# A change to a kernel

A Trainium2 kernel in Tile for eight cores. Each change is traced through the code before it is run; then its result is given, and at the end why.

## The inputs

From the reference program:

~~~python
kernel_name = 'mk_xattn_seq_d1_seqx_r4_64a91f'
~~~

The reference program's inputs, by name, type and shape, before any split over the cores:

~~~text
x: bfloat16 [16, 112, 320]
ctx_2048: bfloat16 [16, 375, 512]
fside_S_0: bfloat16 [112]
L0_xattn_W_q: bfloat16 [320, 320]
L0_xattn_W_k: bfloat16 [512, 320]
L0_xattn_W_v: bfloat16 [512, 320]
L0_xattn_W_k_ip: bfloat16 [512, 320]
L0_xattn_W_v_ip: bfloat16 [512, 320]
L0_xattn_W_out: bfloat16 [320, 320]
L0_xattn_b_out: bfloat16 [320]
~~~

## The kernel

This version passes the check below.

~~~python
from contextlib import ExitStack
from concourse import mybir
from concourse.bass import ds
from concourse.bass_primitives import MemoryType
from concourse.libnrt import (
    PhysicalAddress,
    get_dma_mask_from_physical,
    logical_to_physical_core_id,
)
F32 = mybir.dt.float32
BF = mybir.dt.bfloat16
ACT = mybir.ActivationFunctionType
ALU = mybir.AluOpType
AX = mybir.AxisListType
ET = mybir.EngineType
S, C, E, H, DH, T, NIP = 112, 320, 512, 20, 16, 371, 4
TB = 124
NT = (124, 124, 123)
VW_ = 21
CH = 4
CW = CH * S
CS = (128, 128, 64)
CP = 384
LSC = 2.0 ** 20
ZLO, ZHI = 2.0 ** -12, 2.0 ** 24
HC = C // 2
GROUPS = [list(range(8))]
def input_shard_spec():
    b8 = ("core_a", "core_b", "hbm")
    return {"x": (b8, None, None), "ctx_2048": (b8, None, None)}
def kernel(tc, ins, outs):
    nc = tc.nc
    x, ctx, fside = ins["x"], ins["ctx_2048"], ins["fside_S_0"]
    W = {k: ins["L0_xattn_" + k] for k in ("W_q", "W_k", "W_v", "W_k_ip", "W_v_ip", "W_out", "b_out")}
    out = outs[0]
    PE, V, A, G, SP = nc.tensor, nc.vector, nc.scalar, nc.gpsimd, nc.sync
    with ExitStack() as st:
        sb = st.enter_context(tc.sbuf_pool(name="sb", bufs=1))
        ps_s = st.enter_context(tc.psum_pool(name="ps_s", bufs=2))
        ps_y = st.enter_context(tc.psum_pool(name="ps_y", bufs=4))
        def t(shape, dt, name):
            return sb.tile(shape, dt, name=name)
        def bank(kind, shape, dt=F32):
            return {"s": ps_s, "y": ps_y}[kind].tile(shape, dt, name=kind)
        cx = [t([TB, 3, E], BF, f"cx{b}") for b in range(2)]
        ip_sb = t([8, E], BF, "ip_sb")
        wk = t([128, 4, C], BF, "wk")
        wv = t([128, 4, C + 8], BF, "wv")
        wki = t([128, 4, CP], BF, "wki")
        wvi = t([128, 4, CP], BF, "wvi")
        wq = t([128, 3, CP], BF, "wq")
        wo = t([128, 3, C], BF, "wo")
        x_sb = t([S, 2, CP], BF, "x_sb")
        fs_b = t([S, 1], BF, "fs_b")
        fs = t([S, 1], F32, "fs")
        wz = t([128, 512], BF, "wz")
        ident = t([128, 128], BF, "ident")
        m8 = t([128, 8], F32, "m8")
        m2 = t([128, 2], F32, "m2")
        sel = t([128, CH, CH], BF, "sel")
        NPT, NPR = 4, 3
        PT = [t([TB, 3, CW + 16], BF, f"PT{i}") for i in range(NPT)]
        PR = [t([TB, 3, CW + 16], BF, f"PR{i}") for i in range(NPR)]
        kT = [t([128, 3, 3 * TB + 4], BF, f"kT{b}") for b in range(2)]
        qb = [t([128, 3, 2, S], BF, f"qb{b}") for b in range(2)]
        va = [t([TB, 3, H, VW_], BF, f"va{b}") for b in range(2)]
        gat = [t([S, 7, C], BF, f"gat{b}") for b in range(2)]
        cT = [t([128, 4, 3 * TB], BF, f"cT{b}") for b in range(2)]
        U = [[t([TB, 3 * TB], BF, f"U{b}{i}") for i in range(3)] for b in range(2)]
        xT = t([128, 3, 2 * S], BF, "xT")
        qT = t([128, 3, 2 * S], BF, "qT")
        ipn = t([8, E], BF, "ipn")
        sq = t([8, E], F32, "sq")
        n2 = t([8, 1], F32, "n2")
        ipT = t([128, 4, 8], BF, "ipT")
        bdk = t([128, 3, 2, 8, 4], BF, "bdk")
        bdv = t([128, 3, 2, 8, 4], BF, "bdv")
        RW = CH * VW_ + CH
        rs = t([S, 10, RW], F32, "rs")
        w = [t([S, H], F32, f"w{b}") for b in range(2)]
        ez = [t([S, H], F32, f"ez{b}") for b in range(2)]
        rz = [t([S, H], F32, f"rz{b}") for b in range(2)]
        at = [t([S, CP // DH, DH], BF, f"at{b}") for b in range(2)]
        aT = [t([128, 3, S], BF, f"aT{b}") for b in range(2)]
        aip = t([S, 2, 80], F32, "aip")
        VWt = [t([97, C], BF, f"VW{b}") for b in range(2)]
        pbT = [t([97, S], BF, f"pbT{b}") for b in range(2)]
        zc = t([S, 10, CH], F32, "zc")
        zi = t([S, 10, CH], BF, "zi")
        zn = t([1, 10 * CH], F32, "zn")
        zs = t([1, 1], F32, "zs")
        ones = t([S, 128], BF, "ones")
        mr = t([S, CH], F32, "mr")
        pf = t([S, CH, T], BF, "pf")
        pts = t([TB, CH, 3, S], BF, "pts")
        kst = t([DH, CH, T + 1], BF, "kst")
        qst = t([DH, CH, S], BF, "qst")
        cxs = t([TB, 2, 3, E], BF, "cxs")
        vas = t([TB, 2, 3, H, VW_], BF, "vas")
        sqs = t([S, E], BF, "sqs")
        nst = t([S, CH], F32, "nst")
        pbx = t([80, S], BF, "pbx")
        nq = t([S, 10, CH], F32, "nq")
        dr = st.enter_context(tc.tile_pool(name="dr", bufs=1, space=MemoryType.DRAM))
        kd = dr.tile([2 * C, T + 1], BF, name="kd")
        qd = dr.tile([2 * C, S], BF, name="qd")
        osb = [t([S, C], BF, f"osb{b}") for b in range(2)]
        oview = out.rearrange("(r b) s c -> b s r c", b=2)
        def w512(w):
            return w[:, :].rearrange("(k p) c -> p k c", p=128)
        R = {}
        held = {}
        def setup():
            cv = [ctx[b, 0:372, :].rearrange("(p j) e -> p j e", j=3) for b in range(2)]
            A.preload_act_table_set("natural_log_exp_and_others")
            V.memset(x_sb[:, :, C:].bitcast(F32), 0.0)
            V.memset(wz[:], 0.0)
            V.memset(wq[:, :, C:].bitcast(F32), 0.0)
            V.memset(wq[64:128, 2, 0:C].bitcast(F32), 0.0)
            V.memset(wvi[:, :, C:].bitcast(F32), 0.0)
            V.memset(wo[64:128, 2, :].bitcast(F32), 0.0)
            for b in range(2):
                V.memset(at[b][:, H:, :].bitcast(F32), 0.0)
            SP.dma_start(out=cx[0][:, 0, :], in_=cv[0][:, 0, :])
            SP.dma_start(out=cx[0][:, 1:3, :], in_=cv[0][:, 1:3, :])
            SP.dma_start(out=x_sb[:, 0, 0:C], in_=x[0, :, :])
            SP.dma_start(out=wq[:, 0:2, 0:C], in_=W["W_q"][0:256, :].rearrange("(k p) c -> p k c", p=128))
            SP.dma_start(out=wq[0:64, 2, 0:C], in_=W["W_q"][256:320, :])
            for b in range(2):
                SP.dma_start(out=ip_sb[4 * b:4 * b + 4, :], in_=ctx[b, 371:375, :])
            SP.dma_start(out=wk[:], in_=w512(W["W_k"]))
            SP.dma_start(out=x_sb[:, 1, 0:C], in_=x[1, :, :])
            SP.dma_start(out=wv[:, :, 0:C], in_=w512(W["W_v"]))
            SP.dma_start(out=cx[1][:], in_=cv[1])
            SP.dma_start(out=wki[:, :, 0:C], in_=w512(W["W_k_ip"]))
            SP.dma_start(out=wvi[:, :, 0:C], in_=w512(W["W_v_ip"]))
            SP.dma_start(out=wo[:, 0:2, :], in_=W["W_out"][0:256, :].rearrange("(k p) c -> p k c", p=128))
            SP.dma_start(out=wo[0:64, 2, :], in_=W["W_out"][256:320, :])
            pz = bank("y", [128, 512])
            for _ in range(4):
                PE.matmul(pz[:], lhsT=wz[:, 0:128], rhs=wz[:], start=True, stop=True)
            G.memset(ident[:], 1.0)
            G.affine_select(out=ident[:], in_=ident[:], pattern=[[-1, 128]], compare_op=ALU.is_equal,
                            fill=0.0, base=0, channel_multiplier=1)
            G.memset(m8[:], DH ** -0.5)
            G.affine_select(out=m8[:], in_=m8[:], pattern=[[-16, 8]], compare_op=ALU.is_ge,
                            fill=0.0, base=0, channel_multiplier=1)
            G.affine_select(out=m8[:], in_=m8[:], pattern=[[16, 8]], compare_op=ALU.is_ge,
                            fill=0.0, base=15, channel_multiplier=-1)
            V.tensor_reduce(out=m2[:], in_=m8[:].rearrange("p (k s) -> p s k", s=2), axis=AX.X, op=ALU.add)
            G.dma_start(out=fs_b[:], in_=fside[:].unsqueeze(1))
            for b in range(2):
                G.memset(VWt[b][64:96, :].bitcast(F32), 0.0)
                G.memset(pbT[b][64:96, :].bitcast(F32), 0.0)
                G.memset(pbT[b][96:97, :], 1.0)
                G.dma_start(out=VWt[b][96:97, :], in_=W["b_out"][:].unsqueeze(0))
            for p_ in PT + PR:
                G.memset(p_[:, :, CW:CW + 16], 0.0)
            for b in range(2):
                G.memset(va[b][:, :, :, 16:17], 1.0)
                G.memset(kT[b][:, :, 3 * TB:], 0.0)
            G.memset(ones[:], 1.0)
            G.memset(sel[:], 0.0)
            G.memset(sel[:].rearrange("p a b -> p (a b)")[:, 0:CH * CH:CH + 1], 1.0)
            held["cc"] = st.enter_context(tc.collective(replica_groups=GROUPS, shared_outs=[g[:] for g in gat], sems=3))
            G.tensor_copy(out=fs[:], in_=fs_b[:])
        def ctr_half(b, pc, half, js=(0, 1, 2)):
            for j in js:
                for k in (2 * half, 2 * half + 1):
                    PE.transpose(pc[half][:, k % 2, j * TB:(j + 1) * TB], cx[b][:, j, 128 * k:128 * (k + 1)], ident[0:TB, 0:TB])
        def cev(b, pc, half, eng):
            (V.tensor_copy if eng is V else A.copy)(out=cT[b][:, 2 * half:2 * half + 2, :], in_=pc[half][:])
        def xtrans(b, kind="y"):
            bs = slice(b * S, (b + 1) * S)
            px = bank(kind, [128, 3, S], BF)
            for k in range(3):
                PE.transpose(px[:, k, :], x_sb[:, b, 128 * k:128 * (k + 1)], ident[0:S, 0:S])
            V.tensor_copy(out=xT[:, :, bs], in_=px[:])
        def qproj(b, kind="y"):
            bs = slice(b * S, (b + 1) * S)
            pq = bank(kind, [128, 3, S])
            for i in range(3):
                c0 = 192 if (b, i) == (1, 2) else 128 * i
                for k in range(3):
                    PE.matmul(pq[:, i, :], lhsT=wq[:, k, c0:c0 + 128], rhs=xT[:, k, bs], start=k == 0, stop=k == 2)
            A.copy(out=qT[:, :, bs], in_=pq[:])
        def qblk(b, eng, i0, i1):
            bs = slice(b * S, (b + 1) * S)
            r, m = (slice(64 * b, 64 * b + 64) if i0 == 2 else slice(0, 128)), i1 - i0
            n = r.stop - r.start
            eng.tensor_tensor(out=qb[b][r, i0:i1], in0=qT[r, i0:i1, bs].unsqueeze(2).broadcast_to([n, m, 2, S]),
                              in1=m2[r, :].unsqueeze(1).unsqueeze(3).broadcast_to([n, m, 2, S]), op=ALU.mult)
        def kproj2():
            pk = [bank("y", [128, 420])[:, 0:3 * TB] for _ in range(2)]
            for k in range(4):
                for b in range(2):
                    PE.matmul(pk[b][64 * b:64 * b + 64], lhsT=wk[:, k, 256:C], rhs=cT[b][:, k, :], start=k == 0, stop=k == 3)
            for b in range(2):
                A.copy(out=kT[b][64 * b:64 * b + 64, 2, 0:3 * TB], in_=pk[b][64 * b:64 * b + 64])
        def kproj(b, i, kind="y"):
            pk = bank(kind, [128, 420])[:, 0:3 * TB]
            for k in range(4):
                PE.matmul(pk[0:CS[i]], lhsT=wk[:, k, 128 * i:128 * i + CS[i]], rhs=cT[b][:, k, :], start=k == 0, stop=k == 3)
            A.copy(out=kT[b][0:CS[i], i, 0:3 * TB], in_=pk[0:CS[i]])
        def gram(b, i, kind="y"):
            pg = held["pg", b, i] = bank(kind, [TB, 3 * TB])
            for k in range(4):
                PE.matmul(pg[:, i * TB:], lhsT=cT[b][:, k, i * TB:(i + 1) * TB], rhs=cT[b][:, k, i * TB:], start=k == 0, stop=k == 3)
        def gevac(b, i):
            pg = held["pg", b, i]
            V.tensor_copy(out=U[b][i][:, i * TB:(i + 1) * TB], in_=pg[:, i * TB:(i + 1) * TB])
            if i < 2:
                A.mul(out=U[b][i][:, (i + 1) * TB:], in_=pg[:, (i + 1) * TB:], mul=2.0)
        def gram_(b, i):
            gram(b, i)
            gevac(b, i)
        def vproj(b, j, kind="y"):
            pv = bank(kind, [TB, C + 8])
            for k in range(4):
                PE.matmul(pv[:], lhsT=cT[b][:, k, j * TB:(j + 1) * TB], rhs=wv[:, k, :], start=k == 0, stop=k == 3)
            A.copy(out=va[b][:, j, :, 0:16], in_=pv[:, 0:C].rearrange("p (h d) -> p h d", d=16))
            V.tensor_copy(out=va[b][:, j, :, 17:21], in_=pv[:, C + 4 * b:C + 4 * b + 4].unsqueeze(1).broadcast_to([TB, H, 4]))
        def ip_sq():
            A.activation(out=sq[:], in_=ip_sb[:], func=ACT.Square, accum_out=n2[:])
        def ip_ln():
            V.tensor_scalar(out=n2[:], in0=n2[:], scalar1=1e-24, scalar2=None, op0=ALU.max)
            A.activation(out=n2[:], in_=n2[:], func=ACT.Ln, scale=LSC)
            A.activation(out=n2[:], in_=n2[:], func=ACT.Exp, scale=-0.5)
        def ip_nrm():
            V.tensor_scalar(out=ipn[:], in0=ip_sb[:], scalar1=n2[:], scalar2=0.5 * LSC, op0=ALU.mult, op1=ALU.mult)
        def ip_trans(kind="y"):
            pt = bank(kind, [128, 8, 8], BF)
            for k in range(4):
                PE.transpose(pt[:, k, :], ip_sb[:, 128 * k:128 * (k + 1)], ident[0:8, 0:8])
                PE.transpose(pt[:, 4 + k, :], ipn[:, 128 * k:128 * (k + 1)], ident[0:8, 0:8])
            V.tensor_copy(out=wv[:, :, C:C + 8], in_=pt[:, 4:8, :])
            V.tensor_copy(out=ipT[:], in_=pt[:, 0:4, :])
        def ip_kv(wt, bd, kind="y"):
            pk = bank(kind, [128, 3, 2, 4])
            for i in range(3):
                for k in range(4):
                    PE.matmul(pk[:, i], lhsT=wt[:, k, 128 * i:128 * (i + 1)], rhs=ipT[:, k, :], start=k == 0, stop=k == 3)
            for i in range(3):
                nh = CS[i] // 16
                if i == 2 and bd is bdk:
                    m = m8[:].rearrange("p (b h) -> p b h", b=2)
                else:
                    m = m8[:, 0:nh].unsqueeze(1).broadcast_to([128, 2, nh])
                V.tensor_tensor(out=bd[:, i, :, 0:nh, :], in0=pk[:, i].unsqueeze(2).broadcast_to([128, 2, nh, 4]),
                                in1=m.unsqueeze(3).broadcast_to([128, 2, nh, 4]), op=ALU.mult)
        def ip_score(b, kind="y"):
            pa = bank(kind, [S, 80])
            for i in range(3):
                nh = CS[i] // 16
                PE.matmul(pa[:, 32 * i:32 * i + 4 * nh], lhsT=qT[:, i, b * S:(b + 1) * S], rhs=bdk[:, i, b, 0:nh, :], start=True, stop=True)
            V.tensor_copy(out=aip[:, b, :], in_=pa[:])
        def ip_vw(b, late=False, kind="y"):
            pw = bank(kind, [80, C])
            for i in range(3):
                nh = CS[i] // 16
                PE.matmul(pw[32 * i:32 * i + 4 * nh, :], lhsT=bdv[:, i, b, 0:nh, :], rhs=wo[:, i, :], start=True, stop=True)
            held["pw", b] = pw
            if not late:
                ip_vw_out(b)
        def ip_vw_out(b):
            A.mul(out=VWt[b][0:80, :], in_=held["pw", b][:], mul=DH ** 0.5)
        seq = [(0, c) for c in range(5)] + [(1, c) for c in range(4, -1, -1)]
        def row0(b, c):
            return 64 * b if c == 4 else 64 * (c % 2)
        def score(ns, js):
            tiles = {n: bank("s", [128, 2, 512]) for n in ns}
            for j in js:
                o = (j - js[0]) * 2 * S
                for n in ns:
                    b, c = seq[n]
                    for p in range(2):
                        r = row0(b, c) + 32 * p
                        PE.matmul(tiles[n][:, p, o:o + 2 * S], lhsT=kT[b][r:r + 32, c // 2, j * TB:j * TB + 128],
                                  rhs=qb[b][r:r + 32, c // 2, :, :], start=True, stop=True)
            for n in ns:
                for j in js:
                    o = (j - js[0]) * 2 * S
                    A.activation(out=PT[n % NPT][0:NT[j], j, 0:CW].rearrange("p (a f) -> p a f", a=2),
                                 in_=tiles[n][0:NT[j], :, o:o + 2 * S], func=ACT.Exp)
        def score_last(pairs):
            tiles = [bank("s", [128, 2, 512]) for _ in range(2)]
            for q, ns in enumerate(pairs):
                for p in range(2):
                    for n, t_ in zip(ns, tiles):
                        b, c = seq[n]
                        r = row0(b, c) + 32 * p
                        PE.matmul(t_[:, p, q * 2 * S:(q + 1) * 2 * S], lhsT=kT[b][r:r + 32, c // 2, 2 * TB:2 * TB + 128],
                                  rhs=qb[b][r:r + 32, c // 2, :, :], start=True, stop=True)
            for q, ns in enumerate(pairs):
                for n, t_ in zip(ns, tiles):
                    A.activation(out=PT[n % NPT][0:NT[2], 2, 0:CW].rearrange("p (a f) -> p a f", a=2),
                                 in_=t_[0:NT[2], :, q * 2 * S:(q + 1) * 2 * S], func=ACT.Exp)
        def ymul(n, j, kind="y", cuts=(0, CW)):
            b, c = seq[n]
            P_, Q_ = PT[n % NPT], PR[n % NPR]
            for f0, f1 in zip(cuts, cuts[1:]):
                y_ = bank(kind, [128, 512])
                for i2 in range(j + 1):
                    PE.matmul(y_[0:NT[j], f0:f1], lhsT=U[b][i2][0:NT[i2], j * TB:j * TB + NT[j]],
                              rhs=P_[0:NT[i2], i2, f0:f1], start=i2 == 0, stop=i2 == j)
                V.tensor_tensor(out=Q_[0:NT[j], j, f0:f1], in0=y_[0:NT[j], f0:f1], in1=P_[0:NT[j], j, f0:f1], op=ALU.mult)
        def pv(r, n):
            b, c = seq[n]
            for hh in range(CH):
                for j in range(3):
                    PE.matmul(r[:, hh * VW_:(hh + 1) * VW_], lhsT=PT[n % NPT][0:NT[j], j, hh * S:hh * S + 128],
                              rhs=va[b][0:NT[j], j, CH * c + hh, :], start=j == 0, stop=j == 2)
        NSQ = (1, 2, 3, 4, 6, 7, 8)
        def pv_nsq(n, kind="y"):
            b, c = seq[n]
            r = bank(kind, [128, RW])
            pv(r, n)
            if n in NSQ:
                nsq(r[:, CH * VW_:], n - 1, (0, 2) if n == 7 else (0,))
            m = RW if n in NSQ else CH * VW_
            A.copy(out=rs[:, 5 * b + c, 0:m], in_=r[0:S, 0:m])
            return r
        def presum(n):
            Q_ = PR[n % NPR]
            G.tensor_tensor(out=Q_[:, 0, 0:CW], in0=Q_[:, 0, 0:CW], in1=Q_[:, 1, 0:CW], op=ALU.add)
            if n != 6:
                G.tensor_tensor(out=Q_[0:NT[2], 0, 0:CW], in0=Q_[0:NT[2], 0, 0:CW], in1=Q_[0:NT[2], 2, 0:CW], op=ALU.add)
        def nsq(q, n, js, first=True, last=True):
            for j in js:
                for hh in range(CH):
                    PE.matmul(q, lhsT=PR[n % NPR][0:NT[j], j, hh * S:hh * S + 128], rhs=sel[0:NT[j], hh, :],
                              start=first and j == js[0] and hh == 0, stop=last and j == js[-1] and hh == CH - 1)
        tl = [dict(fu=t([S, H, 4], F32, f"fu{b}"), mx=t([S, H], F32, f"mx{b}"), sm=t([S, H], F32, f"sm{b}"),
                   pb=t([S, H, 4], BF, f"pb{b}")) for b in range(2)]
        def rv(b, c0, c1):
            return rs[:, 5 * b + c0:5 * b + c1, 0:CH * VW_].rearrange("p c (h w) -> p c h w", w=VW_)
        def hv(x_, c0, c1):
            return x_[:, CH * c0:CH * c1].rearrange("p (c h) -> p c h", h=CH)
        def tail_ez(b, c0, c1):
            z = rv(b, c0, c1)[:, :, :, 16]
            V.scalar_tensor_tensor(out=hv(ez[b], c0, c1), in0=z, scalar=1e-24, in1=z, op0=ALU.mult, op1=ALU.mult)
        def tail_rz(b, c0, c1):
            V.reciprocal(out=hv(rz[b], c0, c1), in_=rv(b, c0, c1)[:, :, :, 16])
        def tail_a(b, c0, c1, eng):
            eng.tensor_tensor(out=at[b][:, CH * c0:CH * c1, :].rearrange("p (c h) d -> p c h d", h=CH), in0=rv(b, c0, c1)[:, :, :, 0:16],
                              in1=hv(rz[b], c0, c1).unsqueeze(3).broadcast_to([S, c1 - c0, CH, DH]), op=ALU.mult)
        def tail_w(b, c0, c1, src=None):
            if src is None:
                o = 5 * b + (-1 if b else 1)
                src = rs[:, o + c0:o + c1, CH * VW_:]
            V.tensor_tensor(out=hv(w[b], c0, c1), in0=src, in1=hv(ez[b], c0, c1), op=ALU.max)
        def tail_l1(b, c0, c1):
            A.activation(out=hv(w[b], c0, c1), in_=hv(w[b], c0, c1), func=ACT.Ln, scale=LSC)
        def tail_l2(b, c0, c1):
            A.activation(out=hv(w[b], c0, c1), in_=hv(w[b], c0, c1), func=ACT.Exp, scale=-0.5)
        def tail_ln(b):
            tail_l1(b, 0, 5)
            tail_l2(b, 0, 5)
        def tail_at(b, kind="y", late=False):
            pa = bank(kind, [128, 3, S], BF)
            for i in range(3):
                PE.transpose(pa[:, i, :], at[b][:, 8 * i:8 * (i + 1), :], ident[0:S, 0:S])
            if late:
                held["pa", b] = pa
            else:
                A.copy(out=aT[b][:], in_=pa[:])
        def hr(c0, c1):
            return slice(CH * c0, CH * c1)
        def tail_c1(b, c0=0, c1=5):
            V.tensor_tensor(out=tl[b]["fu"][:, hr(c0, c1)].rearrange("p (c h) n -> p c h n", h=CH), in0=rv(b, c0, c1)[:, :, :, 17:21],
                            in1=hv(w[b], c0, c1).unsqueeze(3).broadcast_to([S, c1 - c0, CH, 4]), op=ALU.mult)
        def tail_c2(b, c0=0, c1=5):
            fu = tl[b]["fu"][:, hr(c0, c1)]
            V.tensor_tensor(out=fu, in0=fu, in1=aip[:, b, 4 * CH * c0:4 * CH * c1].rearrange("p (h n) -> p h n", n=4), op=ALU.add)
        def tail_c3(b, c0=0, c1=5):
            d, r = tl[b], hr(c0, c1)
            V.tensor_reduce(out=d["mx"][:, r], in_=d["fu"][:, r], axis=AX.X, op=ALU.max)
        def tail_c4(b, c0=0, c1=5):
            d, r = tl[b], hr(c0, c1)
            V.tensor_tensor(out=d["fu"][:, r], in0=d["fu"][:, r], in1=d["mx"][:, r].unsqueeze(2).broadcast_to([S, CH * (c1 - c0), 4]),
                            op=ALU.subtract)
        def tail_ex(b, c0=0, c1=5):
            fu = tl[b]["fu"][:, hr(c0, c1)]
            A.activation(out=fu, in_=fu, func=ACT.Exp)
        def tail_d1(b, c0=0, c1=5):
            d, r = tl[b], hr(c0, c1)
            V.tensor_reduce(out=d["sm"][:, r], in_=d["fu"][:, r], axis=AX.X, op=ALU.add)
        def tail_d2(b, c0=0, c1=5):
            sm = tl[b]["sm"][:, hr(c0, c1)]
            V.reciprocal(out=sm, in_=sm)
        def tail_d3g(b):
            d = tl[b]
            G.tensor_scalar(out=d["sm"][:], in0=d["sm"][:], scalar1=fs[:], scalar2=None, op0=ALU.mult)
            G.tensor_tensor(out=d["pb"][:], in0=d["fu"][:], in1=d["sm"][:].unsqueeze(2).broadcast_to([S, H, 4]), op=ALU.mult)
        def tail_d3(b, c0=0, c1=5):
            d, r = tl[b], hr(c0, c1)
            V.scalar_tensor_tensor(out=d["pb"][:, r], in0=d["fu"][:, r], scalar=fs[:],
                                   in1=d["sm"][:, r].unsqueeze(2).broadcast_to([S, CH * (c1 - c0), 4]), op0=ALU.mult, op1=ALU.mult)
        def tail_pt(b, kind="y", via=None, late=False):
            pp = held["pp", b] = bank(kind, [80, S], BF)
            PE.transpose(pp[:], tl[b]["pb"][:], ident[0:S, 0:S])
            if via is not None:
                V.tensor_copy(out=via[:], in_=pp[:])
                G.tensor_copy(out=pbT[b][0:80, :], in_=via[:])
            elif not late:
                tail_pt_out(b)
        def tail_pt_out(b):
            A.copy(out=pbT[b][0:80, :], in_=held["pp", b][:])
        def tail_o(b, kind="y"):
            tl[b]["po"] = [bank(kind, [S, HC]) for _ in range(2)]
            tail_ox(b)
        def tail_ox(b, vs=(0, 1)):
            po = tl[b]["po"]
            for v in vs:
                PE.matmul(po[v][:], lhsT=ident[0:S, 0:S], rhs=x_sb[:, b, HC * v:HC * v + HC], start=True, stop=False)
        def tail_oa(b, i0, i1, vs=(0, 1)):
            for i in range(i0, i1):
                for v in vs:
                    PE.matmul(tl[b]["po"][v][:], lhsT=aT[b][:, i, :], rhs=wo[:, i, HC * v:HC * v + HC],
                              start=False, stop=False)
        def tail_e(b):
            d = tl[b]
            po = d["po"]
            for v in range(2):
                PE.matmul(po[v][:], lhsT=pbT[b][:], rhs=VWt[b][:, HC * v:HC * v + HC], start=False, stop=True)
            A.copy(out=osb[b][:, 0:HC], in_=po[0][:])
            (V.tensor_copy if b else A.copy)(out=osb[b][:, HC:C], in_=po[1][:])
        def z_excess(c0, c1, eng=G, src=None):
            src = rs[:, c0:c1, 0:CH * VW_] if src is None else src
            z = src.rearrange("p c (h w) -> p c h w", w=VW_)[:, :, :, 16]
            eng.tensor_scalar(out=zc[:, c0:c1], in0=z, scalar1=ZLO, scalar2=ZHI, op0=ALU.max, op1=ALU.min)
            eng.tensor_tensor(out=zi[:, c0:c1], in0=zc[:, c0:c1], in1=z, op=ALU.subtract)
        def z_sum():
            pc = bank("y", [128, 10 * CH])
            PE.matmul(pc[:], lhsT=ones[:], rhs=zi[:], start=True, stop=True)
            A.activation(out=zn[:], in_=pc[0:1], func=ACT.Copy, accum_out=zs[:])
        def z_load():
            return nc.values_load(zs[:].bitcast(mybir.dt.int32), engines=(ET.PE, ET.DVE, ET.Activation, ET.Pool, ET.SP),
                                  skip_runtime_bounds_check_because="only compared, never used as an address")
        def redo():
            for b in range(2):
                for src, dst, c0, c1, t0 in ((kT[b], kd, 0, T + 1, 64 * b), (qT, qd, b * S, (b + 1) * S, 64 * b)):
                    r0 = b * C
                    A.dma_start(out=dst[r0:r0 + 256, :].rearrange("(i p) t -> p i t", p=128), in_=src[:, 0:2, c0:c1])
                    A.dma_start(out=dst[r0 + 256:r0 + C, :], in_=src[t0:t0 + 64, 2, c0:c1])
                G.tensor_copy(out=cxs[:, b], in_=cx[b][:])
                G.tensor_copy(out=vas[:, b], in_=va[b][:])
            with tc.For_i(0, 2) as b:
                with tc.For_i(0, 5) as c:
                    redo_chunk(b, c, b * 5 + c)
            for b in range(2):
                tail_ez(b, 0, 5)
                tail_w(b, 0, 5, nq[:, 5 * b:5 * b + 5, :])
                tail_ln(b)
                tail_rz(b, 0, 5)
                tail_a(b, 0, 5, G)
                for f in (tail_c1, tail_c2, tail_c3, tail_c4, tail_ex):
                    f(b)
            tail_at(0, "s")
            tail_at(1, "s")
            for po in tl[0]["po"]:
                PE.matmul(po[:], lhsT=wz[:, 0:S], rhs=wz[:, 0:HC], start=False, stop=True)
            tail_ox(0)
            tail_oa(0, 0, 3)
            tail_d1(1)
            for f in (tail_d1, tail_d2, tail_d3g):
                f(0)
            tail_pt(0, "s", via=pbx)
        def redo_chunk(b, c, n):
            A.dma_start(out=kst[:], in_=kd[ds(n * 64, 64), :].rearrange("(h d) t -> d h t", d=DH))
            A.dma_start(out=qst[:], in_=qd[ds(n * 64, 64), :].rearrange("(h d) s -> d h s", d=DH))
            f = bank("s", [128, 2, 512])
            r, p_s = f[0:S, 0, 0:CH * VW_].rearrange("p (h w) -> p h w", w=VW_), f[0:S, 1, 0:T]
            for h in range(CH):
                PE.matmul(p_s, lhsT=qst[:, h, :], rhs=kst[:, h, 0:T], start=True, stop=True)
                V.tensor_reduce(out=mr[:, h:h + 1], in_=p_s, axis=AX.X, op=ALU.max)
                G.tensor_scalar(out=mr[:, h:h + 1], in0=mr[:, h:h + 1], scalar1=-(DH ** -0.5), scalar2=None, op0=ALU.mult)
                A.activation(out=pf[:, h, :], in_=p_s, func=ACT.Exp, bias=mr[:, h:h + 1], scale=DH ** -0.5)
                p_t = bank("s", [TB, 3, S], BF)
                for j in range(3):
                    PE.transpose(p_t[0:NT[j], j, :], pf[:, h, j * TB:j * TB + NT[j]], ident[0:S, 0:S])
                A.copy(out=pts[:, h, 0:2, :], in_=p_t[:, 0:2, :])
                A.copy(out=pts[0:NT[2], h, 2, :], in_=p_t[0:NT[2], 2, :])
                p_c = bank("s", [S, E])
                for j in range(3):
                    PE.matmul(p_c[:], lhsT=pts[0:NT[j], h, j, :], rhs=cxs[0:NT[j], ds(b, 1), j, :], start=j == 0, stop=j == 2)
                A.activation(out=sqs[:], in_=p_c[:], func=ACT.Square, accum_out=nst[:, h:h + 1])
            for h in range(CH):
                for j in range(3):
                    PE.matmul(r[:, h, :], lhsT=pts[0:NT[j], h, j, :], rhs=vas[0:NT[j], ds(b, 1), j, ds(c * CH + h, 1), :],
                              start=j == 0, stop=j == 2)
            V.tensor_copy(out=rs[:, ds(n, 1), 0:CH * VW_], in_=f[0:S, 0:1, 0:CH * VW_])
            G.tensor_copy(out=nq[:, ds(n, 1), :], in_=nst[:].unsqueeze(1))
        def warm(n, w=CW, kind="s"):
            pz = bank(kind, [128, 512])
            for _ in range(n):
                PE.matmul(pz[:, 0:w], lhsT=wz[:, 0:128], rhs=wz[:, 0:w], start=True, stop=True)
        def send(b):
            cc = held["cc"]
            recv = cc.sems[b]
            for arm in tc.SwitchCoreId([ET.Pool, ET.SP]):
                base = arm.logical - arm.logical % 8
                rank = arm.logical % 8
                phys = [logical_to_physical_core_id(base + r, arm.node_id_4, trn_type="TRN2") for r in range(8)]
                assert phys[rank] == arm.pa.phys
                if rank == 0:
                    cc.wait_entry_barrier(synchronizes=[gat[b][:]])
                    n = sum(bin(get_dma_mask_from_physical(phys[r], phys[0])).count("1") for r in range(1, 8))
                    cc.wait_inc(recv, n, acquire=[gat[b][:]])
                    SP.dma_start(out=oview[b][:, 0, :], in_=osb[b][:])
                    SP.dma_start(out=oview[b][:, 1:8, :], in_=gat[b][:])
                else:
                    mask = get_dma_mask_from_physical(phys[rank], phys[0])
                    pa = PhysicalAddress.from_phys(phys[0], node_id=arm.node_id_4)
                    cc.remote_dma(gat[b][:, rank - 1, :], osb[b][:], remote_sem=recv, pid=pa.pnc, routing_id=pa.rid,
                                  dma_engine_mask=mask, local_sem=cc.sems[2])
                    if b == 1:
                        cc.wait_inc(cc.sems[2], 2 * bin(mask).count("1"), acquire_for_writing=[o[:] for o in osb],
                                    block_collective=True)
        with tc.manual_schedule(engines={ET.PE, ET.DVE, ET.Activation, ET.Pool, ET.SP}):
            setup()
            pc0 = [bank("s", [128, 2, 3 * TB], BF) for _ in range(2)]
            ctr_half(0, pc0, 0, (0,))
            ctr_half(0, pc0, 1, (0,))
            ctr_half(0, pc0, 0, (1, 2))
            cev(0, pc0, 0, V)
            ctr_half(0, pc0, 1, (1, 2))
            cev(0, pc0, 1, A)
            ip_sq()
            xtrans(0)
            gram(0, 0)
            qproj(0)
            gevac(0, 0)
            ip_ln()
            qblk(0, V, 0, 2)
            kproj(0, 0)
            ip_nrm()
            gram(0, 1)
            gram(0, 2)
            gevac(0, 1)
            gevac(0, 2)
            xtrans(1)
            score((0, 1), (0, 1))
            ip_trans()
            qblk(0, V, 2, 3)
            qproj(1)
            qblk(1, G, 0, 2)
            qblk(1, G, 2, 3)
            G.tensor_copy(out=wki[:, :, C:], in_=wki[:, :, 256:C])
            vproj(0, 0)
            vproj(0, 1)
            vproj(0, 2)
            score((0, 1), (2,))
            def f_ct1(half):
                if half == 0:
                    held["pc"] = [bank("y", [128, 2, 3 * TB], BF) for i in range(2)]
                ctr_half(1, held["pc"], half)
                cev(1, held["pc"], half, (V, A)[half])
            def f_w0():
                q4 = bank("y", [128, CH])
                nsq(q4[:], 4, (0,))
                tail_w(0, 0, 4)
                tail_w(0, 4, 5, q4[0:S].unsqueeze(1))
                tail_ln(0)
            fill = {
                (0, 0): lambda: kproj(0, 1),
                (0, 2): lambda: f_ct1(0),
                (0, 3): lambda: f_ct1(1),
                (1, 0): lambda: score((2, 3), (0, 1)),
                (1, 1): lambda: kproj2(),
                (1, 3): lambda: score_last(((2, 3), (4, 5))),
                (2, 0): lambda: ip_kv(wki, bdk),
                (2, 1): lambda: kproj(1, 1),
                (2, 2): lambda: ip_kv(wvi, bdv),
                (3, 0): lambda: score((4, 5), (0, 1)),
                (3, 1): lambda: gram_(1, 0),
                (3, 2): lambda: vproj(1, 0),
                (4, 0): lambda: gram_(1, 1),
                (4, 1): lambda: (vproj(1, 1), ip_score(0)),
                (4, 2): lambda: vproj(1, 2),
                (4, 3): lambda: gram_(1, 2),
                (5, 0): lambda: score((6, 7), (0, 1)),
                (5, 1): lambda: (tail_ez(0, 0, 5), tail_rz(0, 0, 5), f_w0(), kproj(1, 0)),
                (5, 2): lambda: tail_c1(0),
                (5, 3): lambda: (score_last(((6, 7), (8, 9))), ip_score(1), tail_c2(0)),
                (6, 0): lambda: (tail_a(0, 0, 5, G), tail_c3(0)),
                (6, 1): lambda: (tail_c4(0), tail_ex(0)),
                (6, 3): lambda: (score((8, 9), (0, 1)), tail_d1(0)),
                (7, 0): lambda: (tail_d2(0), tail_d3g(0)),
                (7, 2): lambda: tail_rz(1, 3, 5),
                (8, 2): lambda: tail_at(0, "s"),
            }
            for n in range(9):
                def slot(k):
                    if (n, k) in fill:
                        fill[n, k]()
                ymul(n, 0)
                slot(0)
                ymul(n, 1)
                slot(1)
                ymul(n, 2)
                slot(2)
                if n < 8:
                    pv_nsq(n)
                if n < 8:
                    presum(n)
                slot(3)
            ymul(9, 0)
            z_excess(0, 5)
            tail_a(1, 3, 5, G)
            ymul(9, 1)
            ymul(9, 2, cuts=(0, CW // 2, CW))
            pv_nsq(8, "s")
            pv_nsq(9, "s")
            z_excess(6, 10)
            q9 = bank("y", [128, 2, CH])
            nsq(q9[:, 1, :], 8, (0, 1, 2))
            nsq(q9[:, 0, :], 9, (0, 1), last=False)
            tail_ez(1, 1, 5)
            tail_rz(1, 1, 3)
            tail_w(1, 2, 5)
            tail_ez(1, 0, 1)
            z_excess(5, 6, V)
            tail_a(1, 1, 3, G)
            tail_l1(1, 2, 5)
            tail_l2(1, 2, 5)
            nsq(q9[:, 0, :], 9, (2,), first=False)
            tail_w(1, 0, 2, q9[0:S])
            tail_rz(1, 0, 1)
            tail_a(1, 0, 1, G)
            tail_l1(1, 0, 2)
            tail_pt(0, "s", late=True)
            ip_vw(0, late=True, kind="s")
            tail_o(0)
            tail_l2(1, 0, 2)
            z_sum()
            tail_pt_out(0)
            ip_vw_out(0)
            tail_oa(0, 0, 3)
            tail_at(1, late=True)
            tail_c1(1, 2, 5)
            tail_c2(1, 2, 5)
            tail_c1(1, 0, 2)
            tail_c3(1, 2, 5)
            tail_c2(1, 0, 2)
            tail_c4(1, 2, 5)
            tail_c3(1, 0, 2)
            tail_c4(1, 0, 2)
            zv = z_load()
            tail_ex(1, 2, 5)
            tail_ex(1, 0, 2)
            A.copy(out=aT[1][:], in_=held["pa", 1][:])
            tail_d1(1)
            with tc.If(zv != 0, preferred_fallthrough_block=True):
                redo()
            tail_e(0)
            send(0)
            ip_vw(1)
            tl[1]["po"] = [bank("y", [S, HC]) for _ in range(2)]
            tail_ox(1, (0,))
            tail_oa(1, 0, 3, (0,))
            tail_d2(1)
            tail_d3(1)
            tail_ox(1, (1,))
            tail_oa(1, 0, 3, (1,))
            tail_pt(1)
            tail_e(1)
            send(1)
~~~

## The check

Each version is built for the chip and then run in the instruction-level simulator with its race detector on. The run must end, and the outputs must be finite and agree with the reference within bounds. A version can fail by a data race, a semaphore race, a deadlock, NaN or inf, wrong values, a read of memory that it has not written, or a refusal by the build. The simulator fills memory that was never written with NaN and refuses most reads of bytes that still belong to an earlier tile. Tile gives a tile its slot at its first write; tiles of one tag take their slots in the order in which the code first writes them, while other ready work may be reordered; a deadlock over slots is found when the kernel is built.

## Change 1, to the kernel above

~~~diff
--- before.py
+++ after.py
@@ -353,6 +353,8 @@
             A.activation(out=hv(w[b], c0, c1), in_=hv(w[b], c0, c1), func=ACT.Ln, scale=LSC)
         def tail_l2(b, c0, c1):
             A.activation(out=hv(w[b], c0, c1), in_=hv(w[b], c0, c1), func=ACT.Exp, scale=-0.5)
+        def tail_pw(b, c0, c1):
+            G.tensor_scalar(out=hv(w[b], c0, c1), in0=hv(w[b], c0, c1), scalar1=LSC, scalar2=-0.5, op0=ALU.mult, op1=ALU.pow)
         def tail_ln(b):
             tail_l1(b, 0, 5)
             tail_l2(b, 0, 5)
@@ -622,17 +624,15 @@
             tail_ez(1, 0, 1)
             z_excess(5, 6, V)
             tail_a(1, 1, 3, G)
-            tail_l1(1, 2, 5)
-            tail_l2(1, 2, 5)
+            tail_pw(1, 2, 5)
             nsq(q9[:, 0, :], 9, (2,), first=False)
             tail_w(1, 0, 2, q9[0:S])
             tail_rz(1, 0, 1)
             tail_a(1, 0, 1, G)
-            tail_l1(1, 0, 2)
+            tail_pw(1, 0, 2)
             tail_pt(0, "s", late=True)
             ip_vw(0, late=True, kind="s")
             tail_o(0)
-            tail_l2(1, 0, 2)
             z_sum()
             tail_pt_out(0)
             ip_vw_out(0)
~~~

### Trace

1. The hunks in order.
 - Hunk 1 adds `tail_pw`: one `G.tensor_scalar` in place on `w[b]`, shape [112, c1-c0, 4] fp32, with `op0=mult` by `LSC` and `op1=pow` with -0.5.
 - Hunk 2a replaces `tail_l1(1, 2, 5)` and `tail_l2(1, 2, 5)` by `tail_pw(1, 2, 5)`, on `w[1][:, 8:20]`.
 - Hunk 2b replaces `tail_l1(1, 0, 2)` by `tail_pw(1, 0, 2)`, on `w[1][:, 0:8]`.
 - Hunk 2c drops `tail_l2(1, 0, 2)`.
 - No pool, tag, bank, written semaphore or new tile is touched.

2. Arithmetic. The old pair computes exp(-0.5 · ln(2^20 · w)), which is (2^20 · w)^(-0.5). The new instruction multiplies by `LSC` and then raises to -0.5, with operands in the order (w·LSC) pow (-0.5). The factor 2^-10 matches `0.5 * LSC` in `ip_nrm` as before. If pow took the operands reversed, the base would be -0.5 and the result wrong. But `op1` takes the running result as its left operand, as `z*1e-24*z` and `ip_nrm` do for non-swapped forms, and no reverse flag is given. Scale and sign agree.

3. Can the base be zero or negative? A sum in `nsq` could come out negative after bf16 rounding. `tail_w` writes `max(src, ez)`, and `ez` is z·1e-24·z. With z between 2^-12 = `ZLO` and 2^24 = `ZHI`, z² is at least 6e-8, so ez is at least 6e-32, a normal fp32. Times 2^20 it is about 6e-26, and its inverse root about 4e12 is finite. The base stays positive.
 Outside that z range, `zi` is nonzero and `redo()` runs. It rewrites `w` with `tail_w` and `tail_ln`, both left in place, before the final tail, so batch 1 is recomputed there through `tail_ex`.

4. Who writes `w[1]` before each read?
 - Columns 8:20: `tail_w(1, 2, 5)` on Vector comes before `tail_pw(1, 2, 5)`. `tail_rz(1, 1, 3)` and `tail_ez(1, 0, 1)` do not touch `w`.
 - Columns 0:8: `tail_w(1, 0, 2, q9[0:S])` on Vector comes before `tail_pw(1, 0, 2)`.
 - `q9[0:S]` is [112, 2, 4], where index 0 is the `nsq` of n=9 (c=0) and index 1 that of n=8 (c=1). It is unchanged.
 - Readers: `tail_c1(1, 2, 5)` and `tail_c1(1, 0, 2)` on Vector, both after the pow in code order.
 The accesses are plain tile accesses, so the framework tracks the Vector to Pool to Vector dependencies. No write races.

5. Does the missing `tail_l2(1, 0, 2)` leave a half-done value? `tail_pw(1, 0, 2)` carries both steps, and the dropped call was the second half of the removed pair. Each column receives the root exactly once: 8:20 once, 0:8 once. No double transform occurs.

6. Engine order and a cycle. Pool order here is `z_excess(6, 10)`, `tail_a(1, 1, 3, G)`, pow 8:20, `tail_a(1, 0, 1, G)`, pow 0:8.
 - Pow 8:20 waits for `tail_w(1, 2, 5)`, which needs `rs` and `ez`, not later Pool work.
 - `tail_a(1, 0, 1, G)` waits for `tail_rz(1, 0, 1)` on Vector, which sits behind `tail_w(1, 0, 2)`. That one waits for the Tensor `nsq` on `PR[0]`, j=2.
 - None of these waits on a later Pool instruction. `z_sum` needs `zi` from Vector and Pool, both issued earlier.
 The order is acyclic.

7. Legality on Pool. The Trainium skill's GPSIMD page bars PSUM: input and output are both `w[1]`, SBUF fp32, so that rule is met. Cross-core staleness between consecutive Pool instructions needs other partitions. The pow reads partitions 0:112 in place, and its neighbour `tail_a` touches `at` and `rz`, so that rule holds too. The scalars are immediates, and the [112, 3, 4] and [112, 2, 4] patterns resemble other Pool ones. Whether Pool accepts ALU pow is not something the Trainium skill says, so this stays an open risk of refusal.

8. Activation tables. The removed instructions are Ln and Exp in `natural_log_exp_and_others`, preloaded. The other Exp, Square, Copy and `mul` uses remain in that flow, so no load depends on the removed ones. Accumulation and PSUM slots in `ps_s` and `ps_y` keep their first-write order, as no bank line moved.

9. Weighing. No race, cycle, stale read or wrong scale was found. The riskiest new access is the Pool pow on `w[1][:, 0:8]`, closed by `tail_w(1, 0, 2, q9[0:S])` before it and the tracked `tail_c1(1, 0, 2)` after it. The leftover doubt is acceptance of pow on Pool by the build. The forecast is a pass.

Verdict before the run: it passes the check (chance of passing: 80 in 100).

### Result

The version was refused by the build.

~~~text
AssertionError: tensor_scalar on nc.gpsimd: op0=mult and op1=pow must each be one of bypass, add, subtract, mult, max, min, is_equal, is_gt, is_ge, is_le, is_lt, the Pool engine's TENSOR_SCALAR op set (neuron-cc: NCC_IXCG966 "Instruction engine check failed (Pool)"; a bit-vector op pair is a Vector-engine-only form there, NCC_IBIR766). not_equal and the bit-vector ops run on nc.vector.tensor_scalar; divide, pow, mod and abs_max on neither engine's tensor_scalar
~~~

## Trying a fix

Step 7 left the acceptance of pow open; the message settles it. In `tail_pw`, `G.tensor_scalar` pairs `op0=ALU.mult`, which is in the listed Pool set, with `op1=ALU.pow`, which is not. That line of hunk 1 stops the build. Pow is on neither engine's `tensor_scalar`, so moving the line to Vector would not help. The other printed `G.tensor_scalar` calls use only mult, max and min. A repair that keeps the root on Pool must supply (2^20 · w)^(-0.5) there from permitted operations. The fp32 bit pattern gives a seed, 1597463007 minus half the pattern, and two Newton steps y · (1.5 - 0.5 · w · y · y) refine it. Folding 2^-10 into the last step supplies the scale. The tiles `sm` and `mx` of batch 1 are unused until `tail_d1` and `tail_c3`, so they serve as scratch.

~~~diff
--- before.py
+++ after.py
@@ -355,5 +355,13 @@
             A.activation(out=hv(w[b], c0, c1), in_=hv(w[b], c0, c1), func=ACT.Exp, scale=-0.5)
         def tail_pw(b, c0, c1):
-            G.tensor_scalar(out=hv(w[b], c0, c1), in0=hv(w[b], c0, c1), scalar1=LSC, scalar2=-0.5, op0=ALU.mult, op1=ALU.pow)
+            wv_, y_, h_ = w[b][:, hr(c0, c1)], tl[b]["sm"][:, hr(c0, c1)], tl[b]["mx"][:, hr(c0, c1)]
+            G.tensor_copy(out=h_, in_=wv_.bitcast(mybir.dt.int32))
+            G.tensor_scalar(out=h_, in0=h_, scalar1=-0.5, scalar2=1597463007.0, op0=ALU.mult, op1=ALU.add)
+            G.tensor_copy(out=y_.bitcast(mybir.dt.int32), in_=h_)
+            for g, o_ in ((1.0, y_), (LSC ** -0.5, wv_)):
+                G.tensor_tensor(out=h_, in0=wv_, in1=y_, op=ALU.mult)
+                G.tensor_tensor(out=h_, in0=h_, in1=y_, op=ALU.mult)
+                G.tensor_scalar(out=h_, in0=h_, scalar1=-0.5 * g, scalar2=1.5 * g, op0=ALU.mult, op1=ALU.add)
+                G.tensor_tensor(out=o_, in0=y_, in1=h_, op=ALU.mult)
         def tail_ln(b):
             tail_l1(b, 0, 5)
~~~

Only copies, mult and add remain on Pool, so the refused pair is gone. The seed is within about 4 percent, and two steps bring it near 5e-6; rounding the pattern to fp32 moves it by at most 64 units. No tile is added, and the later writers of `sm` and `mx` come after in code order. The new risk is the int32 view: the two copies must convert values between int32 and fp32. That is the larger doubt, and a pass is likely. Chance of passing: 84 in 100.

The patched version passed the check.

The run confirms that the build takes the seed and the two Newton steps on Pool and that the outputs stay within bounds; it measured neither the 4 percent nor the 5e-6, and the patched version was not run on a chip. The patch cures the fault and gives up the single instruction: each `tail_pw` call is now 11. "Only copies, mult and add remain on Pool" is true of `tail_pw` alone; `z_excess` keeps max, min and subtract.

## Why change 1 failed

Each of the two ops of a Pool `tensor_scalar` must come from that instruction's fixed list, whatever the shapes and values. The rule comes from the message. Before the change these lines were safe because `tail_l1` and `tail_l2` built the inverse root on ScalarE, as Ln and then Exp, and asked Pool for no root at all.

On a chip. The build refuses this version, so no program exists and nothing reaches a chip.

The trace in hindsight. Step 7 reached the deciding question, "Whether Pool accepts ALU pow", and left it as "an open risk of refusal", which step 9 then outweighed with a pass. It drew comfort from patterns that "resemble other Pool ones", but only the access patterns do: `ALU.pow` stands nowhere in the passing kernel, which builds each inverse root from `ACT.Ln` and `ACT.Exp`, even for `n2[:]`, of shape [8, 1]. That was a warning, though not the op list itself.

Step 2 supports the operand order of `pow` with `z*1e-24*z` and `ip_nrm`, but both only multiply, and a product is the same in either order, so they show nothing about it. The patched version has no `pow`, so its pass does not settle that order either.

Steps 4 and 6 hold for the change as written: the column ranges and the acyclic Pool order agree with the code. The refusal came before either could matter.

To carry over. When a change writes a Pool `tensor_scalar`, check `op0` and `op1` each against that instruction's op set: `pow` is outside it, and outside the Vector form as well. An op that no printed instruction of that kind and engine uses is unproven there, not forbidden: no Pool `tensor_scalar` of the passing kernel uses `add`, yet the op set lists it and the patch builds with it.
